# A change to a kernel

A Trainium2 kernel in raw Bass. Each change is traced through the code before it is run; then its result is given, and at the end why.

## The inputs

The reference program's inputs, by name, type and shape:

~~~text
x: float32 [4, 256, 256]
ctx_1024: float32 [4, 256, 128]
L0_attn_wq: float32 [512, 256]
L0_attn_wk: float32 [128, 256]
L0_attn_wv: float32 [64, 256]
L0_attn_wo: float32 [256, 256]
L0_attn_lambda_q1: float32 [8]
L0_attn_lambda_k1: float32 [8]
L0_attn_lambda_q2: float32 [8]
L0_attn_lambda_k2: float32 [8]
L0_xattn_Wq: float32 [128, 128]
L0_xattn_bq: float32 [128]
L0_xattn_Wk: float32 [128, 128]
L0_xattn_bk: float32 [128]
L0_ffn_norm1_w: float32 [256]
L0_ffn_norm2_w: float32 [256]
L0_ffn_wq: float32 [256, 2048]
L0_ffn_wk: float32 [256, 512]
L0_ffn_wv: float32 [256, 512]
L0_ffn_wo: float32 [2048, 256]
L0_ffn_gate_w: float32 [256, 8]
L0_ffn_w1: float32 [8, 256, 512]
L0_ffn_w3: float32 [8, 256, 512]
L0_ffn_w2: float32 [8, 512, 256]
~~~

## The kernel

This version passes the check below. Parts that the changes do not touch are left out, as marked.

~~~python
from contextlib import ExitStack
import math
import numpy as np
import concourse.bass as bass
from concourse import mybir
P = 128
B, T, D = 4, 256, 256
TT, DT = T // P, D // P
H1, G1, HD1 = 32, 8, 8
REP1 = H1 // G1
PTN = 5
SLOT = 64
C2 = 128
H3, G3, HD3 = 16, 4, 128
REP3 = H3 // G3
E, F = 8, 512
FT = F // P
NTOK = B * T
NT = NTOK // P
LAMBDA_INIT = 0.8 - 0.6 * math.exp(-0.3 * 12)
# ... lines 21 to 24 left out
AX = mybir.AxisListType
# ... lines 26 to 28 left out
class Ring:
    def __init__(self, filled, emptied, uses):
        self.filled, self.emptied, self.half = filled, emptied, uses // 2
    def wait_empty(self, eng, b, u):
        eng.wait_ge(self.emptied[u % 2], b * self.half + u // 2 + 1)
    def wait_filled(self, eng, b, u):
        eng.wait_ge(self.filled[u % 2], b * self.half + u // 2 + 1)
    def wait_emptied(self, eng, b, u):
        eng.wait_ge(self.emptied[u % 2], b * self.half + u // 2 + 2)
S_PROJ, S_KT, S_QT, S_MAX, S_QT2, S_EXP, S_USES = 0, 2, 4, 8, 32, 36, 60
A_NAMES = ["q2", "k2", "energy"]
for _g in range(G1):
    A_NAMES += [("pv", _g)] + ([("turn_o", _g - 1)] if _g else [])
A_NAMES += [("turn_o", G1 - 1), "turn_att1", "wo1", "turn_att2", "turn_x1", "x_m"]
A_USE = {name: n for n, name in enumerate(A_NAMES)}
K_NAMES = ["turn_n1", ("v3", 0), ("v3", 1)] + [("p3", c) for c in range((G3 + H3) // 2)]
for _c in range(H3 // 2 + 1):
    K_NAMES += [("s3", 2 * _c), ("s3", 2 * _c + 1)] if _c < H3 // 2 else []
    K_NAMES += [("turn_p", 2 * _c - 2), ("turn_p", 2 * _c - 1), ("pv3", _c - 1)] if _c else []
# ... lines 48 to 75 stand in the diff
    ctx = ExitStack()
    with ctx:
        def sb(name, shape, dt=F32):
            return ctx.enter_context(nc.sbuf_tensor(name, shape, dt))
        def sem(name):
            return ctx.enter_context(nc.semaphore(name))
        psS = ctx.enter_context(nc.psum_tensor("psS", [P, 2, 1024], F32))
        psA = ctx.enter_context(nc.psum_tensor("psA", [P, 2, 512], F32))
        psK = ctx.enter_context(nc.psum_tensor("psK", [P, 2, 512], F32))
        ident = sb("ident", [P, P])
        identb = sb("identb", [P, P], BF16)
# ... lines 87 to 92 stand in the diff
        rope1s = sb("rope1s", [P, TT, 2, HD1])
        rope3s = sb("rope3s", [P, 2, T])
        lams = sb("lams", [P, 4, HD1])
        lamp = sb("lamp", [P, 2, HD1])
        lamd = sb("lamd", [P, 2])
        lame = sb("lame", [P, 2])
# ... lines 99 to 103 left out
        w3 = sb("w3", [P, DT, (H3 + 2 * G3) * HD3])
        wq3, wk3, wv3 = w3[:, :, 0:2048], w3[:, :, 2048:2560], w3[:, :, 2560:3072]
        wo3 = sb("wo3", [P, H3, D])
        gates = sb("gates", [P, DT, E])
        xTs = sb("xTs", [P, DT, T])
        xs = sb("xs", [P, TT, D])
# ... lines 110 to 116 left out
        kpack = sb("kpack", [P, 2 * G1, 2, SLOT], BF16)
        QT = sb("QT", [P, H1, T], BF16)
        KT = sb("KT", [P, 2 * G1, 2, T], BF16)
        Vx = sb("Vx", [P, TT, G1, 32])
# ... lines 121 to 126 left out
        att1 = sb("att1", [P, TT, D])
        tT = sb("tT", [P, DT, T])
        x1 = sb("x1", [P, TT, D])
        x2 = sb("x2", [P, TT, D])
# ... lines 131 to 139 left out
        x2b = sb("x2b", [P, TT, D])
        xnb = sb("xnb", [P, TT, D])
        nT = sb("nT", [P, DT, T])
        hb = nT
# ... lines 144 to 147 left out
        ra = sb("ra", [P, 2, 2, T])
        rb = sb("rb", [P, 2, 2, T])
        QK3 = sb("QK3", [P, G3 + H3, T])
        mx3 = sb("mx3", [P, 2, 4])
        sm3 = sb("sm3", [P, 2, 4])
        rc3 = sb("rc3", [P, 2, 4])
        P3 = sb("P3", [P, 2, 2, 384])
        PT3 = sb("PT3", [P, 2, 384])
        O3 = QK3[:, G3:G3 + H3, :]
# ... lines 157 to 175 left out
        sil = ra[:, :, :, :].rearrange("p c a t -> p c (a t)")
        hT = QK3[:, 0:16, :].rearrange("p (f c) t -> p f (c t)", f=FT)
# ... lines 178 to 193 left out
        K = Ring([sem(f"K_filled{i}") for i in range(2)], [sem(f"K_emptied{i}") for i in range(2)], len(K_NAMES))
# ... lines 195 to 210 left out
        att2_max = sem("att2_max")
        att2_ready = sem("att2_ready")
        xn_ready = sem("xn_ready")
        varb_ready = sem("varb_ready")
        rstdb_ready = sem("rstdb_ready")
        acc_ready = sem("acc_ready")
# ... lines 217 to 223 stand in the diff
        norm3 = sem("norm3")
        lam_dots = sem("lam_dots")
        lam_exp = sem("lam_exp")
        lg_filled = sem("lg_filled")
        top_diff = sem("top_diff")
        top_exp = sem("top_exp")
# ... lines 230 to 240 left out
        block = ctx.enter_context(nc.Block())
        @block.sync
        def _(sp):
# ... lines 244 to 259 left out
            def spill(b):
                sp.wait_ge(acc_ready, b + 1)
                sp.dma_start(acc_dram[bass.ds(b, 1), :, :, :].rearrange("o p t d -> p (o t) d"), x2b[:]).then_inc(spilled, 16)
                K.wait_emptied(sp, b, K_USE["turn_n2"])
# ... lines 264 to 273 left out
            sp.dma_start(rope3s[:], rope3).then_inc(ld_w3v, 16)
# ... lines 275 to 277 left out
            sp.dma_start(wo3[:], w3o.rearrange("(k p) n -> p k n", p=P)).then_inc(ld_w3o, 16)
# ... lines 279 to 284 left out
            def load_expert(e, i):
                sp.dma_start(e1s[i], e1[bass.ds(e, 1), :, :].rearrange("o (k p) f -> p (o k) f", p=P)).then_inc(ld_e[i], 16)
                sp.dma_start(e3s[i], e3[bass.ds(e, 1), :, :].rearrange("o (k p) f -> p (o k) f", p=P)).then_inc(ld_e[i], 16)
# ... lines 288 to 292 left out
            A.wait_emptied(sp, B - 1, A_USE["x_m"])
            sp.wait_ge(spilled, 1 + 32 * (B - 1))
            reload(0, B - 1)
            for c in (8, 9):
                K.wait_emptied(sp, B - 1, K_USE["p3", c])
# ... lines 298 to 300 left out
            sp.wait_ge(spilled, 1 + 32 * B)
# ... lines 302 to 311 left out
        def _(pe):
            mm = pe.matmul
            def project1(b):
                pe.wait_ge(ld_xT, b * 16 + 16)
                for t in range(TT):
# ... lines 317 to 321 left out
                    last.then_inc(S.filled[t], 1)
            def queries2(b):
                pe.wait_ge(ld_c, b * 16 + 16)
                for name, w in (("q2", wq2), ("k2", wk2)):
                    u = A_USE[name]
                    A.wait_empty(pe, b, u)
                    mm(psA[:, u % 2, 0:T], w[:], cTs[:], start=True, stop=True).then_inc(A.filled[u % 2], 1)
            def energy2(b):
# ... lines 330 to 334 left out
                last.then_inc(A.filled[u % 2], 1)
            def turn(b, u, src):
# ... lines 337 to 339 left out
                last.then_inc(S.filled[u % 2], 1)
# ... lines 341 to 346 left out
            def max_scores(b, n):
# ... lines 348 to 362 left out
                last.then_inc(S.filled[u % 2], 1)
            def scoresT(b, g):
# ... lines 365 to 369 left out
                for s in range(2):
# ... lines 371 to 375 left out
                    last.then_inc(S.filled[(u + s) % 2], 1)
# ... lines 377 to 383 left out
                last.then_inc(S.filled[(u + 2) % 2], 1)
            def values1(b, g):
# ... lines 386 to 398 left out
                last.then_inc(A.filled[u % 2], 1)
            def turn_o(b, g):
                u = A_USE["turn_o", g]
                A.wait_emptied(pe, b, A_USE["pv", g])
# ... lines 403 to 405 left out
                last.then_inc(A.filled[u % 2], 1)
            def turn4(ring, ps, b, u, src):
# ... lines 408 to 411 left out
                last.then_inc(ring.filled[u % 2], 1)
            def rows(b, u, rhs):
# ... lines 414 to 418 left out
                last.then_inc(A.filled[u % 2], 1)
            def front(b, step, n):
                if step == "proj":
                    project1(b)
                elif step == "ctx":
                    queries2(b)
                elif step == "energy":
                    energy2(b)
                elif step == "kt":
                    turn_k(b, n)
                elif step == "qt":
                    turn_q(b, S_QT, n)
                elif step == "max":
                    max_scores(b, n)
                elif step == "qt2":
                    pe.wait_ge(maxed1, b + 1)
                    turn_q(b, S_QT2, n)
                elif step == "sT":
                    scoresT(b, n)
                elif step == "pv":
                    values1(b, n)
                elif step == "ot":
                    turn_o(b, n)
                elif step == "at":
                    pe.wait_ge(attn1, b + 1)
                    turn4(A, psA, b, A_USE["turn_att1"], att1)
                elif step == "wo":
                    A.wait_emptied(pe, b, A_USE["turn_att1"])
                    rows(b, A_USE["wo1"], wo1)
                elif step == "a2t":
                    pe.wait_ge(att2_ready, b + 1)
                    turn4(A, psA, b, A_USE["turn_att2"], att2)
                elif step == "x1t":
                    pe.wait_ge(x1_ready, b + 1)
                    turn4(A, psA, b, A_USE["turn_x1"], x1)
                elif step == "xm":
                    A.wait_emptied(pe, b, A_USE["turn_att2"])
                    A.wait_emptied(pe, b, A_USE["turn_x1"])
                    rows(b, A_USE["x_m"], q2T)
            def values3_project(b, t):
                u = K_USE["v3", t]
                K.wait_emptied(pe, b, K_USE["turn_n1"])
                K.wait_empty(pe, b, u)
                for k in range(DT):
                    last = mm(psK[:, u % 2, :], nT[:, k, t * P:(t + 1) * P], wv3[:, k, :], start=(k == 0), stop=(k == DT - 1))
                last.then_inc(K.filled[u % 2], 1)
            def heads3_project(b, c):
                u = K_USE["p3", c]
                K.wait_empty(pe, b, u)
                for a in range(2):
                    h = 2 * c + a
                    w, n = (wk3, h) if h < G3 else (wq3, h - G3)
                    for k in range(DT):
                        last = mm(psK[:, u % 2, a * T:(a + 1) * T], w[:, k, n * P:(n + 1) * P], nT[:, k, :],
                                  start=(k == 0), stop=(k == DT - 1))
                last.then_inc(K.filled[u % 2], 1)
            def scores3(b, c):
                pe.wait_ge(summed3, b * 10 + 4 + c)
                for a in range(2):
                    h = 2 * c + a
                    u = K_USE["s3", h]
                    K.wait_empty(pe, b, u)
                    q, k = QK3[:, G3 + h, :], QK3[:, h // REP3, :]
                    o = psK[:, u % 2, 0:384]
                    mm(o[:, 0:P], q[:, 0:P], k[:, 0:P], start=True, stop=False)
                    mm(o[:, 0:P], identb[:], maskb[:], start=False, stop=True)
                    mm(o[:, P:384], q[:, P:T], k[:, :], start=True, stop=True)
                    mm(o[:, T:384], identb[:], maskb[:], start=False, stop=True, skip_group_check=True).then_inc(K.filled[u % 2], 1)
            def turn_p(b, c):
                pe.wait_ge(norm3, b * 8 + c + 1)
                for a in range(2):
                    u = K_USE["turn_p", 2 * c + a]
                    K.wait_empty(pe, b, u)
                    src = P3[:, c % 2, a, :]
                    for lo in (0, P, T):
                        last = pe.transpose(psK[:, u % 2, lo:lo + P], src[:, lo:lo + P], ident[:])
                    last.then_inc(K.filled[u % 2], 1)
            def values3(b, c):
                u = K_USE["pv3", c]
                for a in range(2):
                    K.wait_emptied(pe, b, K_USE["turn_p", 2 * c + a])
                K.wait_empty(pe, b, u)
                for a in range(2):
                    g = (2 * c + a) // REP3
                    o = psK[:, u % 2, a * T:(a + 1) * T]
                    mm(o, V3[:, 0, g * P:(g + 1) * P], PT3[:, a, 0:T], start=True, stop=True)
# ... lines 505 to 520 stand in the diff
                    turn4(K, psK, b, K_USE["turn_n1"], xnb)
                elif step == "v3":
                    values3_project(b, n)
                elif step == "p3":
                    heads3_project(b, n)
                elif step == "s3":
                    scores3(b, n)
                elif step == "pt3":
                    turn_p(b, n)
# ... lines 530 to 554 stand in the diff
            pe.wait_ge(ld_gate, 16)
            for u in (len(K_NAMES) - 2, len(K_NAMES) - 1):
                K.wait_emptied(pe, B - 1, u)
            for t in range(NT):
                for k in range(DT):
                    last = mm(psK[:, 0, t * E:(t + 1) * E], n2T[:, k, t * P:(t + 1) * P], gates[:, k, :],
                              start=(k == 0), stop=(k == DT - 1))
            last.then_inc(lg_filled, 1)
            with pe.Fori(0, E // 2) as ep:
                for i in range(2):
                    pe.wait_ge(ld_e[i], ep * 48 + 48)
                    for f in range(FT):
                        for c in range(2):
                            pe.wait_ge(U_read[c], ep * 8 + 4 * i + f + 1)
                            pe.wait_ge(h_ready[c], ep * 8 + 4 * i + f + 1)
                            for k in range(DT):
                                last = mm(psS[:, c, 0:512], e1s[i][:, k, f * P:(f + 1) * P], n2T[:, k, c * 512:(c + 1) * 512],
                                          start=(k == 0), stop=(k == DT - 1))
                            last.then_inc(U_filled[c], 1)
                            for k in range(DT):
                                last = mm(psS[:, c, 512:1024], e3s[i][:, k, f * P:(f + 1) * P], n2T[:, k, c * 512:(c + 1) * 512],
                                          start=(k == 0), stop=(k == DT - 1))
                            last.then_inc(W_filled[c], 1)
                    for t in range(NT):
# ... lines 579 to 581 left out
                        for f in range(FT):
                            last = mm(psA[:, t % 2, 0:D], hT[:, f, t * P:(t + 1) * P], e2s[i][:, f, :],
# ... lines 584 to 586 left out
        def _(dve):
            v = nc.vector
            n_ = [0]
            base = [0]
            def link(ins):
                ins.then_inc(vec_step, 1)
                n_[0] += 1
                dve.wait_ge(vec_step, base[0] + n_[0])
            def rope1_products(b, t):
# ... lines 596 to 600 left out
                v.tensor_tensor(rt1[:].rearrange("p (h d) -> p h d", d=HD1), qk, c.unsqueeze(1).broadcast_to([P, 80, HD1]), ALU.mult)
                r = rt2[:].rearrange("p (h d) -> p h d", d=HD1)
                v.tensor_tensor(r[:, :, 0:4], qk[:, :, 4:8], s[:, 0:4].unsqueeze(1).broadcast_to([P, 80, 4]), ALU.mult)
                v.tensor_tensor(r[:, :, 4:8], qk[:, :, 0:4], s[:, 4:8].unsqueeze(1).broadcast_to([P, 80, 4]),
                                ALU.mult).then_inc(roped1, 1)
                v.tensor_copy(Vx[:, t, :, 0:HD1], psS[:, t, 640:704].rearrange("p (g d) -> p g d", d=HD1)).then_inc(S.emptied[t], 1)
            def pack(b, t):
# ... lines 608 to 610 left out
                for parts, src, done in (((0, 3), hib, high1), ((3, 2), midb, mid1), ((5, 1), lob, low1)):
                    dve.wait_ge(done, b * TT + t + 1)
# ... lines 613 to 621 left out
            def evac_k(b, t):
# ... lines 623 to 626 left out
                v.tensor_copy(KT[64:128, :, 1, t * P:(t + 1) * P], src[64:128]).then_inc(S.emptied[u % 2], 1)
            def evac_q(b, u0, t):
                for s in range(2):
                    u = u0 + 2 * t + s
                    S.wait_filled(dve, b, u)
                    v.tensor_copy(QT[:, 16 * s:16 * s + 16, t * P:(t + 1) * P],
                                  psT[:, u % 2, :].rearrange("p (j q) -> p j q", q=P)).then_inc(S.emptied[u % 2], 1)
            def maxima1(b, n):
# ... lines 635 to 637 left out
                v.tensor_reduce(negm[:, t, s * H1 + 2 * j0:s * H1 + 2 * (j0 + pairs)],
                                psS[:, u % 2, :].rearrange("p (h k) -> p h k", h=2 * pairs),
                                AX.X, ALU.max, negate=True).then_inc(S.emptied[u % 2], 1)
# ... lines 641 to 648 left out
            def qk2_evacuate(b):
                for i, name in enumerate(("q2", "k2")):
                    u = A_USE[name]
                    A.wait_filled(dve, b, u)
                    v.tensor_scalar(q2T[:, i, :], psA[:, u % 2, 0:T], b2s[:, i:i + 1], None, ALU.add).then_inc(A.emptied[u % 2], 1)
# ... lines 654 to 658 left out
            def att2_normalise(b):
                A.wait_emptied(dve, b, A_USE["energy"])
                link(v.reciprocal(sm2[:], sm2[:]))
                v.tensor_tensor(att2[:], att2[:], sm2[:].unsqueeze(2).broadcast_to([P, TT, T]), ALU.mult).then_inc(att2_ready, 1)
            def normalise1(b, g):
# ... lines 664 to 670 left out
                v.tensor_tensor(on1[:, i], o[:, :, :, 0:HD1], rs1[:, i].unsqueeze(3).broadcast_to([P, 4, 4, HD1]),
                                ALU.mult).then_inc(A.emptied[u % 2], 1)
# ... lines 673 to 679 left out
            def evac4(b, name, dst):
                u = A_USE[name]
                A.wait_filled(dve, b, u)
                v.tensor_copy(dst[:].rearrange("p k t -> p (k t)"), psA[:, u % 2, :]).then_inc(A.emptied[u % 2], 1)
            def layer_norm(b, name, res, dst, nth):
                u = A_USE[name]
                A.wait_filled(dve, b, u)
                v.tensor_tensor(dst[:], psA[:, u % 2, :].rearrange("p (t d) -> p t d", t=TT), res[:], ALU.add)\
                    .then_inc(A.emptied[u % 2], 1)
                A.wait_emptied(dve, b, u)
                for t in range(TT):
                    ins = v.bn_stats(bst[:, t, :], dst[:, t, :])
                link(ins)
                v.memset(idle_v[:], 0.0)
                for t in range(TT):
                    ins = v.bn_aggr(mv[:, t, :], bst[:, t, :])
                link(ins)
                v.tensor_scalar(var[:], mv[:, :, 1], EPS, None, ALU.add).then_inc(var_ready, 1)
# ... lines 698 to 701 left out
            def front(b, step, n):
                if step == "proj":
                    rope1_products(b, 0)
                elif step == "ctx":
                    qk2_evacuate(b)
                elif step == "energy":
                    energy_max(b)
                elif step == "pack":
                    pack(b, n)
                    if n == 0:
                        rope1_products(b, 1)
                elif step == "kt":
                    evac_k(b, n)
                elif step == "qt":
                    evac_q(b, S_QT, n)
                elif step == "max":
                    maxima1(b, n)
                    if n == 23:
                        pack_maxima(b)
                        att2_normalise(b)
                elif step == "qt2":
                    evac_q(b, S_QT2, n)
                elif step == "ot":
                    normalise1(b, n)
                elif step == "at":
                    evac4(b, "turn_att1", tT)
                elif step == "wo":
                    dve.wait_ge(ld_x, b * 16 + 16)
                    layer_norm(b, "wo1", xs, x1, 0)
                elif step == "a2t":
                    evac4(b, "turn_att2", q2T)
                elif step == "x1t":
                    evac4(b, "turn_x1", tT)
                elif step == "xm":
                    dve.wait_ge(x2_read, b + 1)
                    layer_norm(b, "x_m", x1, x2, 1)
            def rms_norm(b, src, nth):
                for t in range(TT):
                    ins = v.tensor_tensor_reduce(xnb[:, t, :], src[:, t, :], src[:, t, :], 1.0, 0.0, ALU.mult, ALU.add,
                                                 sqb[:, t:t + 1])
                link(ins)
                v.tensor_scalar(varb[:], sqb[:], 1.0 / D, EPS, ALU.mult, ALU.add).then_inc(varb_ready, 1)
            def rms_scale(b, src, nth):
                dve.wait_ge(rstdb_ready, b * 2 + nth + 1)
                for t in range(TT):
                    last = v.tensor_scalar(xnb[:, t, :], src[:, t, :], rstdb[:, t:t + 1], None, ALU.mult)
                last.then_inc(xn_ready, 1)
            def turned_scaled(b, name, w):
                u = K_USE[name]
                K.wait_filled(dve, b, u)
                for k in range(DT):
                    last = v.tensor_scalar(nT[:, k, :], psK[:, u % 2, k * T:(k + 1) * T], nws[:, w, k:k + 1], None, ALU.mult)
                last.then_inc(K.emptied[u % 2], 1)
            def rope3_products(b, c):
                u, i = K_USE["p3", c], c % 2
# ... lines 757 to 780 stand in the diff
                    dve.wait_ge(spilled, b * 32 + 1)
                    v.tensor_copy(x2b[:], x2[:]).then_inc(x2_read, 1)
                    dve.wait_ge(x2_read, b + 2)
                    rms_norm(b, x2b, 0)
                    rms_scale(b, x2b, 0)
                    turned_scaled(b, "turn_n1", 0)
                elif step == "p3":
# ... lines 788 to 807 stand in the diff
            v.memset(qpack[:], 0.0)
            v.memset(kpack[:], 0.0)
            v.memset(Vx[:], 0.0)
            dve.wait_ge(ld_small, 32)
            link(v.tensor_tensor(lamp[:], lams[:, 0:4:2, :], lams[:, 1:4:2, :], ALU.mult))
            v.memset(kpack[:, :, :, 48:51], 1.0)
            v.memset(Vx[:, :, :, HD1:HD1 + 1], 1.0)
            v.tensor_reduce(lamd[:], lamp[:], AX.X, ALU.add).then_inc(lam_dots, 1)
            dve.wait_ge(lam_exp, 1)
            link(v.tensor_tensor(lamd[:, 0:1], lame[:, 0:1], lame[:, 1:2], ALU.subtract))
            v.memset(fac[:, 0, :], 1.0 - LAMBDA_INIT)
            for a in range(2):
                ins = v.tensor_scalar(fac[:, 1, a:a + 1], lamd[:, 0:1], LAMBDA_INIT, 1.0 - LAMBDA_INIT, ALU.add, ALU.mult)
# ... lines 821 to 839 stand in the diff
                back(B - 1, step, n)
            dve.wait_ge(lg_filled, 1)
            link(v.tensor_copy(lg[:].rearrange("p t e -> p (t e)"), psK[:, 0, 0:NT * E]))
            for t in range(NT):
                ins = v.max(top[:, t, :], lg[:, t, :])
            link(ins)
            v.tensor_tensor(pr[:, 0, :], top[:, :, 1], top[:, :, 0], ALU.subtract).then_inc(top_diff, 1)
            for t in range(NT):
                ins = v.max_index(tix[:, t, :], top[:, t, :], lg[:, t, :])
            link(ins)
            link(v.tensor_copy(tixf[:], tix[:]))
            dve.wait_ge(top_exp, 1)
            link(v.tensor_scalar(pr[:, 2, :], pr[:, 1, :], 1.0, None, ALU.add))
            link(v.reciprocal(pr[:, 2, :], pr[:, 2, :]))
            link(v.tensor_tensor(pr[:, 3, :], pr[:, 1, :], pr[:, 2, :], ALU.mult))
            it = iota8[:].unsqueeze(1).broadcast_to([P, NT, E])
            for j, w in ((0, wgt), (1, wgt2)):
                link(v.tensor_tensor(w[:], it, tixf[:, :, j].unsqueeze(2).broadcast_to([P, NT, E]), ALU.is_equal))
                link(v.tensor_tensor(w[:], w[:], pr[:, 2 + j, :].unsqueeze(2).broadcast_to([P, NT, E]), ALU.mult))
            link(v.tensor_tensor(wgt[:], wgt[:], wgt2[:], ALU.add))
            dve.wait_ge(ld_acc, 16 * B)
            with dve.Fori(0, E // 2) as ep:
                for i in range(2):
                    for f in range(FT):
                        for c in range(2):
                            dve.wait_ge(U_read[c], ep * 8 + 4 * i + f + 2)
                            dve.wait_ge(W_filled[c], ep * 8 + 4 * i + f + 1)
                            v.tensor_tensor(hT[:, f, c * 512:(c + 1) * 512], sil[:, c, :], psS[:, c, 512:1024], ALU.mult)\
                                .then_inc(h_ready[c], 1)
                    for t in range(NT):
                        dve.wait_ge(Y_filled[t % 2], ep * 8 + 4 * i + t // 2 + 1)
                        v.scalar_tensor_tensor(out=acc[:, t, :], in0=psA[:, t % 2, 0:D],
                                               scalar=wgt[:, t, bass.ds(ep * 2 + i, 1)],
                                               in1=acc[:, t, :], op0=ALU.mult, op1=ALU.add).then_inc(Y_added[t % 2], 1)
            dve.wait_ge(Y_added[0], E * 4 + 1)
            dve.wait_ge(Y_added[1], E * 4 + 1)
            for t in range(NT):
                ins = v.bn_stats(bstF[:, t, :], acc[:, t, :])
            link(ins)
            for t in range(NT):
                ins = v.bn_aggr(mvF[:, t, :], bstF[:, t, :])
            link(ins)
            v.tensor_scalar(varF[:], mvF[:, :, 1], EPS, None, ALU.add).then_inc(fin_var, 1)
            dve.wait_ge(fin_rstd, 1)
            for t in range(NT):
                v.tensor_scalar(acc[:, t, :], acc[:, t, :], mvF[:, t, 0:1], rstdF[:, t:t + 1],
                                ALU.subtract, ALU.mult).then_inc(fin_ready, 1)
        @block.scalar
        def _(act):
            a_ = nc.scalar
            def exp2(b):
                u = A_USE["energy"]
                act.wait_ge(att2_max, b + 1)
                for n in range(TT):
                    ins = a_.activation(att2[:, n, :], psA[:, u % 2, n * T:(n + 1) * T], ACT.Exp, bias=mx2[:, n:n + 1],
                                        accum_out=sm2[:, n:n + 1])
                ins.then_inc(A.emptied[u % 2], 1)
            def high_parts(b, t):
# ... lines 898 to 900 left out
                a_.copy(hib[:], rt1[:]).then_inc(high1, 1)
                act.wait_ge(rest1, b * TT + t + 1)
                a_.copy(midb[:], rt1[:]).then_inc(mid1, 1)
            def exp1(b, g):
                for c in range(3):
                    u = S_EXP + 3 * g + c
                    before = (3 * g + c - PTN) // 3
                    if before >= 0:
                        A.wait_filled(act, b, A_USE["pv", before])
                    S.wait_filled(act, b, u)
                    a_.activation(PT[:, (3 * g + c) % PTN, :], psS[:, u % 2, :], ACT.Exp, scale=HD1 ** -0.5).then_inc(S.emptied[u % 2], 1)
            def evac_o(b, g):
                u = A_USE["pv", g]
                A.wait_filled(act, b, u)
                if g >= 2:
# ... lines 916 to 922 stand in the diff
                elif step == "sT":
                    exp1(b, n)
                elif step == "pv":
                    evac_o(b, n)
            def evac_v3(b, t):
# ... lines 928 to 933 stand in the diff
                if c >= 2:
                    K.wait_filled(act, b, K_USE["turn_p", 2 * c - 3])
                for a in range(2):
# ... lines 937 to 943 stand in the diff
                u = K_USE["turn_p", h]
                K.wait_filled(act, b, u)
                if h >= 2:
                    K.wait_filled(act, b, K_USE["pv3", h // 2 - 1])
                a_.copy(PT3[:, h % 2, :], psK[:, u % 2, 0:384]).then_inc(K.emptied[u % 2], 1)
            def evac_o3(b, c):
                u = K_USE["pv3", c]
                K.wait_filled(act, b, u)
                a_.copy(O3[:, 2 * c:2 * c + 2, :], psK[:, u % 2, :].rearrange("p (a t) -> p a t", a=2)).then_inc(K.emptied[u % 2], 1)
# ... lines 953 to 976 stand in the diff
            a_.activation(pr[:, 1, :], pr[:, 0, :], ACT.Exp).then_inc(top_exp, 1)
            with act.Fori(0, E // 2) as ep:
                for i in range(2):
                    for f in range(FT):
                        for c in range(2):
                            act.wait_ge(U_filled[c], ep * 8 + 4 * i + f + 1)
                            act.wait_ge(h_ready[c], ep * 8 + 4 * i + f + 1)
                            a_.activation(sil[:, c, :], psS[:, c, 0:512], ACT.Silu).then_inc(U_read[c], 1)
        @block.gpsimd
        def _(pool):
            p_ = nc.gpsimd
            p_.memset(ident[:], 0.0)
# ... lines 989 to 994 stand in the diff
                             pattern=[[-1, P]], channel_multiplier=1).then_inc(pool_step, 1)
            p_.affine_select(out=maskb[:], in_=maskb[:], compare_op=ALU.is_ge, fill=NEG, base=0,
                             pattern=[[-1, P]], channel_multiplier=1)
            p_.affine_select(out=maskTb[:], in_=maskTb[:], compare_op=ALU.is_ge, fill=NEG, base=0,
                             pattern=[[1, P]], channel_multiplier=-1)
            p_.iota(iota8[:], [[1, E]], base=0, channel_multiplier=0, allow_small_or_imprecise_dtypes=True)
            pool.wait_ge(pool_step, 2)
            p_.tensor_copy(identb[:], ident[:]).then_inc(consts_made, 1)
            def split1(b, t):
                pool.wait_ge(roped1, b * TT + t + 1)
                p_.tensor_tensor(rt1[:], rt1[:], rt2[:], ALU.add).then_inc(summed1, 1)
                pool.wait_ge(high1, b * TT + t + 1)
                p_.tensor_tensor(rt1[:], rt1[:], hib[:], ALU.subtract).then_inc(rest1, 1)
                pool.wait_ge(mid1, b * TT + t + 1)
                p_.tensor_tensor(lob[:], rt1[:], midb[:], ALU.subtract).then_inc(low1, 1)
            def front(b, step, n):
                if step == "pack":
                    split1(b, n)
                elif step in ("wo", "xm"):
# ... lines 1014 to 1044 stand in the diff
    from concourse import mybir as _mybir
    from concourse.bass_utils import run_bass_kernel_spmd as _run
    i = {k: _np.asarray(v) for k, v in inputs.items()}
    f32 = _np.float32
    def angles(n, width, theta):
        inv = (1.0 / theta ** (_np.arange(0, width, 2, dtype=f32) / f32(width))).astype(f32)
        return _np.arange(n, dtype=f32)[:, None] * inv[None, :]
    a1 = angles(T, HD1, 10000.0)
    s1 = _np.sin(a1)
# ... lines 1054 to 1060 stand in the diff
        "ctxT": i["ctx_1024"].transpose(0, 2, 1),
        "w1qkv": _np.concatenate([i["L0_attn_wq"].T, i["L0_attn_wk"].T, i["L0_attn_wv"].T], 1),
        "w1o": i["L0_attn_wo"].T,
        "lam": _np.stack([i["L0_attn_lambda_q1"], i["L0_attn_lambda_k1"], i["L0_attn_lambda_q2"], i["L0_attn_lambda_k2"]]),
        "w2q": i["L0_xattn_Wq"].T,
        "w2k": i["L0_xattn_Wk"].T,
        "b2": _np.stack([i["L0_xattn_bq"], i["L0_xattn_bk"]], 1),
        "nw": _np.stack([i["L0_ffn_norm1_w"].reshape(DT, P).T, i["L0_ffn_norm2_w"].reshape(DT, P).T], 1),
        "w3q": i["L0_ffn_wq"], "w3k": i["L0_ffn_wk"], "w3v": i["L0_ffn_wv"], "w3o": i["L0_ffn_wo"],
        "gate": i["L0_ffn_gate_w"],
        "e1": i["L0_ffn_w1"], "e3": i["L0_ffn_w3"], "e2": i["L0_ffn_w2"],
        "rope1": rope1, "rope3": rope3,
# ... lines 1073 to 1075 left out
    for name, a in feed.items():
        a = _np.ascontiguousarray(a)
        arrays[f"in_{name}"] = a
        args.append(nc.dram_tensor(f"in_{name}", a.shape, _mybir.dt.from_np(a.dtype), kind="ExternalInput").ap())
    args.append(nc.dram_tensor("out_0", (B, T, D), _mybir.dt.float32, kind="ExternalOutput").ap())
# ... lines 1081 to 1083 left out
~~~

## The check

Each version is built for the chip and then run in the instruction-level simulator with its race detector on. The run must end, and the outputs must be finite and agree with the reference within bounds. A version can fail by a data race, a semaphore race, a deadlock, NaN or inf, wrong values, a read of memory that it has not written, or a refusal by the build. The simulator fills memory that was never written with NaN and refuses most reads of bytes that still belong to an earlier tile.

## Change 1, to the kernel above

~~~diff
--- before.py
+++ after.py
@@ -48,28 +48,33 @@
 K_NAMES += [("wo3", 0), ("wo3", 1), "turn_n2"]
 K_USE = {name: n for n, name in enumerate(K_NAMES)}
 assert len(A_NAMES) % 2 == 0 and len(K_NAMES) % 2 == 0
-FRONT = [("proj", 0, 5), ("ctx", 0, 2), ("pack", 0, 2), ("energy", 0, 2), ("kt", 0, 1), ("pack", 1, 2), ("kt", 1, 1),
-         ("qt", 0, 2), ("qt", 1, 2)]
-FRONT += [("max", n, 0.8) for n in range(24)] + [("qt2", 0, 2), ("qt2", 1, 2)]
+HEAD = [("proj", 0, 4.7), ("pack", 0, 7), ("pack", 1, 7), ("kt", 0, 2), ("kt", 1, 2), ("qt", 0, 4), ("qt", 1, 4)]
+MID = [("ctx", 0, 2), ("energy", 0, 1), ("exp2", 0, 0)] + [("max", n, 1.6) for n in range(24)] + [("qt2", 0, 5), ("qt2", 1, 5)]
 for _g in range(G1):
-    FRONT += [("sT", _g, 0), ("pv", _g - 1, 4.4)] if _g else [("sT", _g, 3)]
-    FRONT += [("ot", _g - 2, 0.5)] if _g > 1 else []
-FRONT += [("pv", G1 - 1, 1.4), ("ot", G1 - 2, 0.5), ("ot", G1 - 1, 0.5), ("at", 0, 3), ("wo", 0, 4), ("a2t", 0, 2),
-          ("x1t", 0, 2), ("xm", 0, 4)]
-BACK = [("n1", 0, 3), ("v3", 0, 1.8), ("v3", 1, 1.8)] + [("p3", c, 1.8) for c in range((G3 + H3) // 2)]
+    MID += [("sT", _g, 0), ("pv", _g - 1, 7)] if _g else [("sT", _g, 5)]
+    MID += [("ot", _g - 2, 1)] if _g > 1 else []
+MID += [("pv", G1 - 1, 3)]
+TAIL = [("ot", G1 - 2, 1), ("ot", G1 - 1, 3), ("at", 0, 3), ("wo", 0, 6), ("a2t", 0, 4), ("x1t", 0, 4), ("xm", 0, 8)]
+BACK = [("n1", 0, 8), ("v3", 0, 2.5), ("v3", 1, 2.5)] + [("p3", c, 4) for c in range((G3 + H3) // 2)]
 for _c in range(H3 // 2 + 1):
-    BACK += [("s3", _c, 1.8), ("rc3", _c, 0)] if _c < H3 // 2 else []
-    BACK += [("pt3", _c - 1, 1), ("pv3", _c - 1, 1.3)] if _c else []
-BACK += [("wo3", 0, 15), ("n2", 0, 3)]
-def merged():
+    BACK += [("s3", _c, 3)] if _c < H3 // 2 else []
+    BACK += [("pt3", _c - 1, 1), ("pv3", _c - 1, 4)] if _c else []
+    BACK += [("e3", _c, 0)] if _c < H3 // 2 else []
+BACK += [("wo3", t, 15) for t in range(TT)] + [("n2", 0, 4)]
+def merged(*streams):
     both = []
-    for which, steps in ((0, FRONT), (1, BACK)):
+    for which, (begin, end, steps) in enumerate(streams):
         whole, done = sum(x[2] for x in steps), 0.0
         for step, n, cost in steps:
-            both.append((done / whole, which, len(both), step, n))
+            both.append((begin + (end - begin) * done / whole, which, len(both), step, n))
             done += cost
     return [(which, step, n) for _, which, _, step, n in sorted(both)]
-ORDER = merged()
+TAIL_AT, HEAD_AT = 0.78, 0.78
+FIRST = merged((0, TAIL_AT, MID), (TAIL_AT, 1, TAIL), (HEAD_AT, 1, HEAD))
+FIRST = [(max(which - 1, 0), step, n) for which, step, n in FIRST]
+ORDER = merged((0, TAIL_AT, MID), (TAIL_AT, 1, TAIL), (HEAD_AT, 1, HEAD), (0, 1, BACK))
+ORDER = [(max(which - 1, 0), step, n) for which, step, n in ORDER]
+LAST = [x for x in ORDER if x[0] != 1]
 MAX_STEPS = [(s, t, j0, pairs) for s in range(2) for t, pairs in ((0, 4), (1, 2)) for j0 in range(0, H1 // 2, pairs)]
 def decoder_kernel(nc, x, xT, ctxT, w1qkv, w1o, lam, w2q, w2k, b2, nw, w3q, w3k, w3v, w3o, gate,
                    e1, e3, e2, rope1, rope3, out, dbg=None):
@@ -87,6 +92,7 @@
         maskb = sb("maskb", [P, P], BF16)
         maskTb = sb("maskTb", [P, P], BF16)
         neghalf = sb("neghalf", [P, TT])
+        neg1 = sb("neg1", [P, 4])
         iota8 = sb("iota8", [P, E])
         wqkv1 = sb("wqkv1", [P, DT, 704])
         wo1 = sb("wo1", [P, DT, D])
@@ -217,7 +223,8 @@
         spilled = sem("spilled")
         ld_acc = sem("ld_acc")
         ld_n2T = sem("ld_n2T")
-        roped3 = sem("roped3")
+        swapped3 = sem("swapped3")
+        sined3 = sem("sined3")
         summed3 = sem("summed3")
         max3 = sem("max3")
         rec3 = sem("rec3")
@@ -505,16 +512,16 @@
                     last = mm(o[:, P:T], V3[:, 1, g * P:(g + 1) * P], PT3[:, a, T:384], start=False, stop=True,
                               skip_group_check=True)
                 last.then_inc(K.filled[u % 2], 1)
-            def out3(b):
-                for c in (H3 // 2 - 2, H3 // 2 - 1):
-                    K.wait_emptied(pe, b, K_USE["pv3", c])
-                for t in range(TT):
-                    u = K_USE["wo3", t]
-                    K.wait_empty(pe, b, u)
-                    for h in range(H3):
-                        last = mm(psK[:, u % 2, 0:D], O3[:, h, t * P:(t + 1) * P], wo3[:, h, :],
-                                  start=(h == 0), stop=(h == H3 - 1))
-                    last.then_inc(K.filled[u % 2], 1)
+            def out3(b, t):
+                if t == 0:
+                    for c in (H3 // 2 - 2, H3 // 2 - 1):
+                        K.wait_emptied(pe, b, K_USE["pv3", c])
+                u = K_USE["wo3", t]
+                K.wait_empty(pe, b, u)
+                for h in range(H3):
+                    last = mm(psK[:, u % 2, 0:D], O3[:, h, t * P:(t + 1) * P], wo3[:, h, :],
+                              start=(h == 0), stop=(h == H3 - 1))
+                last.then_inc(K.filled[u % 2], 1)
             def back(b, step, n):
                 if step == "n1":
                     pe.wait_ge(xn_ready, 2 * b + 1)
@@ -530,25 +537,30 @@
                 elif step == "pv3":
                     values3(b, n)
                 elif step == "wo3":
-                    out3(b)
+                    out3(b, n)
                 elif step == "n2":
                     pe.wait_ge(xn_ready, 2 * b + 2)
                     turn4(K, psK, b, K_USE["turn_n2"], xnb)
+            def one_pass(b, order):
+                for which, step, n in order:
+                    if which == 2:
+                        back(b, step, n)
+                    else:
+                        front(b + 1 + which, step, n)
             pe.wait_ge(consts_made, 1)
             pe.wait_ge(ld_w1, 32)
             pe.wait_ge(ld_w2, 48)
-            for step, n, _ in FRONT:
+            for step, n, _ in HEAD:
+                front(0, step, n)
+            for which, step, n in FIRST:
                 if step == "wo":
                     pe.wait_ge(ld_w1o, 16)
-                front(0, step, n)
+                front(which, step, n)
             for weights, count in ((ld_w3v, 32), (ld_w3k, 16), (ld_w3q, 16), (ld_w3o, 16)):
                 pe.wait_ge(weights, count)
-            with pe.Fori(0, B - 1) as b:
-                for which, step, n in ORDER:
-                    if which:
-                        back(b, step, n)
-                    else:
-                        front(b + 1, step, n)
+            with pe.Fori(0, B - 2) as b:
+                one_pass(b, ORDER)
+            one_pass(B - 2, LAST)
             for step, n, _ in BACK:
                 back(B - 1, step, n)
             pe.wait_ge(ld_n2T, 16 * B)
@@ -757,24 +769,14 @@
                 K.wait_filled(dve, b, u)
                 if c >= 2:
                     dve.wait_ge(summed3, b * 10 + c)
-                q = psK[:, u % 2, :].rearrange("p (a t) -> p a t", a=2)
-                cs, sn = rope3s[:, 0, :].unsqueeze(1), rope3s[:, 1, :].unsqueeze(1)
-                v.tensor_tensor(ra[:, i], q, cs.broadcast_to([P, 2, T]), ALU.mult)
-                v.tensor_tensor(rb[0:64, i], q[64:128], sn[64:128].broadcast_to([64, 2, T]), ALU.mult)
-                v.tensor_tensor(rb[64:128, i], q[0:64], sn[0:64].broadcast_to([64, 2, T]), ALU.mult).then_inc(K.emptied[u % 2], 1)
+                dve.wait_ge(swapped3, b * 10 + c + 1)
+                v.tensor_tensor(ra[:, i], psK[:, u % 2, :].rearrange("p (a t) -> p a t", a=2),
+                                rope3s[:, 0, :].unsqueeze(1).broadcast_to([P, 2, T]), ALU.mult).then_inc(K.emptied[u % 2], 1)
             def maxima3(b, c):
-                i = c % 2
                 for a in range(2):
-                    u = K_USE["s3", 2 * c + a]
-                    K.wait_filled(dve, b, u)
-                    v.tensor_reduce(mx3[:, i, a:a + 1], psK[:, u % 2, 0:P], AX.X, ALU.max, negate=True)
-                    ins = v.tensor_reduce(mx3[:, i, 2 + a:3 + a], psK[:, u % 2, P:384], AX.X, ALU.max, negate=True)
-                link(ins)
-                v.tensor_scalar(mx3[:, i, :], mx3[:, i, :], HD3 ** -0.5, None, ALU.mult).then_inc(max3, 1)
-            def recip3(b, c):
-                for a in range(2):
-                    K.wait_emptied(dve, b, K_USE["s3", 2 * c + a])
-                v.reciprocal(rc3[:, c % 2, :], sm3[:, c % 2, :]).then_inc(rec3, 1)
+                    K.wait_filled(dve, b, K_USE["s3", 2 * c + a])
+                v.tensor_reduce(mx3[:, c % 2, 0:2], psK[:, :, 0:P], AX.X, ALU.max, negate=True)
+                v.tensor_reduce(mx3[:, c % 2, 2:4], psK[:, :, P:384], AX.X, ALU.max, negate=True).then_inc(max3, 1)
             def back(b, step, n):
                 if step == "n1":
                     dve.wait_ge(x2_ready, b + 1)
@@ -788,20 +790,23 @@
                     rope3_products(b, n)
                 elif step == "s3":
                     maxima3(b, n)
-                elif step == "rc3":
-                    recip3(b, n)
                 elif step == "wo3":
-                    for t in range(TT):
-                        u = K_USE["wo3", t]
-                        K.wait_filled(dve, b, u)
-                        v.tensor_tensor(hb[:, t, :], psK[:, u % 2, 0:D], x2b[:, t, :], ALU.add).then_inc(K.emptied[u % 2], 1)
+                    u = K_USE["wo3", n]
+                    K.wait_filled(dve, b, u)
+                    v.tensor_tensor(hb[:, n, :], psK[:, u % 2, 0:D], x2b[:, n, :], ALU.add).then_inc(K.emptied[u % 2], 1)
+                elif step == "n2":
                     for t in range(TT):
                         K.wait_emptied(dve, b, K_USE["wo3", t])
                     rms_norm(b, hb, 1)
                     v.tensor_tensor(x2b[:], hb[:], x2b[:], ALU.add).then_inc(acc_ready, 1)
                     rms_scale(b, hb, 1)
-                elif step == "n2":
                     turned_scaled(b, "turn_n2", 1)
+            def one_pass(b, order):
+                for which, step, n in order:
+                    if which == 2:
+                        back(b, step, n)
+                    else:
+                        front(b + 1 + which, step, n)
             for start in (*S.emptied, *A.emptied, *K.emptied, *U_read, *h_ready, *Y_added, summed3, x2_read, spilled):
                 dve.sem_inc(start, 1)
             v.memset(KT[:], 0.0)
@@ -821,19 +826,22 @@
             link(ins)
             dve.wait_ge(ld_w1, 32)
             dve.wait_ge(ld_w2, 48)
-            for step, n, _ in FRONT:
+            for step, n, _ in HEAD:
                 front(0, step, n)
+            for which, step, n in FIRST:
+                front(which, step, n)
             first = n_[0]
-            n_[0] = 0
             dve.wait_ge(ld_w3v, 32)
-            with dve.Fori(0, B - 1) as b:
-                base[0] = b * VEC_STEPS + first
-                for which, step, n in ORDER:
-                    if which:
-                        back(b, step, n)
-                    else:
-                        front(b + 1, step, n)
-            assert n_[0] == VEC_STEPS, n_[0]
+            for whole in (True, False):
+                n_[0] = 0
+                if whole:
+                    with dve.Fori(0, B - 2) as b:
+                        base[0] = b * VEC_STEPS + first
+                        one_pass(b, ORDER)
+                else:
+                    base[0] = (B - 2) * VEC_STEPS + first
+                    one_pass(B - 2, LAST)
+                assert n_[0] == VEC_STEPS, n_[0]
             base[0] = (B - 1) * VEC_STEPS + first
             n_[0] = 0
             for step, n, _ in BACK:
@@ -916,7 +924,7 @@
                     A.wait_filled(act, b, A_USE["turn_o", g - 2])
                 a_.copy(OT[:, g % 2, :], psA[:, u % 2, :]).then_inc(A.emptied[u % 2], 1)
             def front(b, step, n):
-                if step == "energy":
+                if step == "exp2":
                     exp2(b)
                 elif step == "pack":
                     high_parts(b, n)
@@ -928,6 +936,14 @@
                 u = K_USE["v3", t]
                 K.wait_filled(act, b, u)
                 a_.copy(V3[:, t, :], psK[:, u % 2, :]).then_inc(K.emptied[u % 2], 1)
+            def swap3(b, c):
+                u, i = K_USE["p3", c], c % 2
+                K.wait_filled(act, b, u)
+                if c >= 2:
+                    act.wait_ge(summed3, b * 10 + c)
+                q = psK[:, u % 2, :].rearrange("p (a t) -> p a t", a=2)
+                a_.copy(rb[0:64, i], q[64:128])
+                a_.copy(rb[64:128, i], q[0:64]).then_inc(swapped3, 1)
             def exp3(b, c):
                 i = c % 2
                 act.wait_ge(max3, b * 8 + c + 1)
@@ -937,7 +953,7 @@
                     u = K_USE["s3", 2 * c + a]
                     for t, (lo, hi) in enumerate(((0, P), (P, 384))):
                         ins = a_.activation(P3[:, i, a, lo:hi], psK[:, u % 2, lo:hi], ACT.Exp,
-                                            bias=mx3[:, i, 2 * t + a:2 * t + a + 1], scale=HD3 ** -0.5,
+                                            bias=mx3[:, i, 2 * t + u % 2:2 * t + u % 2 + 1],
                                             accum_out=sm3[:, i, 2 * t + a:2 * t + a + 1])
                     ins.then_inc(K.emptied[u % 2], 1)
             def evac_p(b, h):
@@ -953,24 +969,31 @@
             def back(b, step, n):
                 if step == "v3":
                     evac_v3(b, n)
-                elif step == "s3":
+                elif step == "p3":
+                    swap3(b, n)
+                elif step == "e3":
                     exp3(b, n)
                 elif step == "pt3":
                     evac_p(b, 2 * n)
                     evac_p(b, 2 * n + 1)
                 elif step == "pv3":
                     evac_o3(b, n)
+            def one_pass(b, order):
+                for which, step, n in order:
+                    if which == 2:
+                        back(b, step, n)
+                    else:
+                        front(b + 1 + which, step, n)
             act.wait_ge(consts_made, 1)
             act.wait_ge(lam_dots, 1)
             a_.activation(lame[:], lamd[:], ACT.Exp).then_inc(lam_exp, 1)
-            for step, n, _ in FRONT:
+            for step, n, _ in HEAD:
                 front(0, step, n)
-            with act.Fori(0, B - 1) as b:
-                for which, step, n in ORDER:
-                    if which:
-                        back(b, step, n)
-                    else:
-                        front(b + 1, step, n)
+            for which, step, n in FIRST:
+                front(which, step, n)
+            with act.Fori(0, B - 2) as b:
+                one_pass(b, ORDER)
+            one_pass(B - 2, LAST)
             for step, n, _ in BACK:
                 back(B - 1, step, n)
             act.wait_ge(top_diff, 1)
@@ -989,6 +1012,7 @@
             p_.memset(maskb[:], 0.0)
             p_.memset(maskTb[:], 0.0)
             p_.memset(neghalf[:], -0.5)
+            p_.memset(neg1[:], -1.0)
             p_.memset(nhF[:], -0.5).then_inc(pool_step, 1)
             pool.wait_ge(pool_step, 1)
             p_.affine_select(out=ident[:], in_=ident[:], compare_op=ALU.not_equal, fill=1.0, base=0,
@@ -1014,31 +1038,44 @@
                     pool.wait_ge(var_ready, b * 2 + (step == "xm") + 1)
                     p_.tensor_tensor(rstd[:], var[:], neghalf[:], ALU.pow).then_inc(rstd_ready, 1)
             def back(b, step, n):
-                if step in ("n1", "wo3"):
-                    pool.wait_ge(varb_ready, b * 2 + (step == "wo3") + 1)
+                if step in ("n1", "n2"):
+                    pool.wait_ge(varb_ready, b * 2 + (step == "n2") + 1)
                     p_.tensor_tensor(rstdb[:], varb[:], neghalf[:], ALU.pow).then_inc(rstdb_ready, 1)
                 elif step == "p3":
+                    i = n % 2
+                    pool.wait_ge(swapped3, b * 10 + n + 1)
+                    p_.tensor_tensor(rb[:, i], rb[:, i], rope3s[:, 1, :].unsqueeze(1).broadcast_to([P, 2, T]), ALU.mult)\
+                        .then_inc(sined3, 1)
                     K.wait_emptied(pool, b, K_USE["p3", n])
-                    p_.tensor_tensor(QK3[:, 2 * n:2 * n + 2, :], ra[:, n % 2], rb[:, n % 2], ALU.add).then_inc(summed3, 1)
-                elif step == "rc3":
+                    pool.wait_ge(sined3, b * 10 + n + 1)
+                    p_.tensor_tensor(QK3[:, 2 * n:2 * n + 2, :], ra[:, i], rb[:, i], ALU.add).then_inc(summed3, 1)
+                elif step == "e3":
                     i = n % 2
+                    for a in range(2):
+                        K.wait_emptied(pool, b, K_USE["s3", 2 * n + a])
+                    p_.tensor_tensor(rc3[:, i, :], sm3[:, i, :], neg1[:], ALU.pow).then_inc(rec3, 1)
                     pool.wait_ge(rec3, b * 8 + n + 1)
                     p_.tensor_tensor(P3[:, i, :, 0:P], P3[:, i, :, 0:P], rc3[:, i, 0:2].unsqueeze(2).broadcast_to([P, 2, P]), ALU.mult)
                     p_.tensor_tensor(P3[:, i, :, P:384], P3[:, i, :, P:384], rc3[:, i, 2:4].unsqueeze(2).broadcast_to([P, 2, T]),
                                      ALU.mult).then_inc(norm3, 1)
-            for step, n, _ in FRONT:
-                front(0, step, n)
-            with pool.Fori(0, B - 1) as b:
-                for which, step, n in ORDER:
-                    if which:
+            def one_pass(b, order):
+                for which, step, n in order:
+                    if which == 2:
                         back(b, step, n)
                     else:
-                        front(b + 1, step, n)
+                        front(b + 1 + which, step, n)
+            for step, n, _ in HEAD:
+                front(0, step, n)
+            for which, step, n in FIRST:
+                front(which, step, n)
+            with pool.Fori(0, B - 2) as b:
+                one_pass(b, ORDER)
+            one_pass(B - 2, LAST)
             for step, n, _ in BACK:
                 back(B - 1, step, n)
             pool.wait_ge(fin_var, 1)
             p_.tensor_tensor(rstdF[:], varF[:], nhF[:], ALU.pow).then_inc(fin_rstd, 1)
-VEC_STEPS = 35
+VEC_STEPS = 27
 def kernel(**inputs):
     import numpy as _np
     import concourse.bacc as _bacc
@@ -1054,7 +1091,7 @@
     rope1 = _np.stack([_np.tile(_np.cos(a1), (1, 2)), _np.concatenate([-s1, s1], 1)], 1).astype(f32)
     a3 = angles(T, HD3, 1000000.0).T
     s3 = _np.sin(a3)
-    rope3 = _np.stack([_np.tile(_np.cos(a3), (2, 1)), _np.concatenate([s3, -s3], 0)], 1).astype(f32)
+    rope3 = (_np.stack([_np.tile(_np.cos(a3), (2, 1)), _np.concatenate([-s3, s3], 0)], 1) * HD3 ** -0.25).astype(f32)
     feed = {
         "x": i["x"],
         "xT": i["x"].transpose(0, 2, 1),
~~~

### Trace

1. The hunks in order.
 - Step lists: FRONT is split into HEAD, MID and TAIL. BACK drops `rc3` and adds `("e3", _c, 0)` after `pt3`/`pv3`. `wo3` becomes two steps. FIRST, ORDER and LAST are made by `merged`.
 - New SBUF `neg1` [P,4]; `roped3` is replaced by semaphores `swapped3` and `sined3`.
 - PE: `out3` takes t; `one_pass` runs fronts b+1 and b+2; the loop has B-2 trips, then LAST.
 - DVE: `rope3_products` keeps one multiply. `maxima3` reads both slots of psK in two reduces, with no link. `recip3` is removed, and `wo3`/`n2` are regrouped.
 - DVE driver: `VEC_STEPS` 35 to 27, asserted twice.
 - ACT: `exp2` becomes its own step; `swap3` is added at `p3`; `exp3` moves from step `s3` to `e3`; the bias index uses `u % 2`, without scale.
 - Pool: memset of `neg1`; the sine multiply at `p3`; the reciprocal by pow at `e3`.
 - Host: rope3 signs are swapped and a factor HD3 ** -0.25 is applied.

2. K ring numbering, which the diff leaves alone. K_NAMES starts with turn_n1 (u=0), v3 (1, 2) and p3 0..9 (3..12). Then `_c`=0 gives s3 0 = 13 and s3 1 = 14. `_c`=1 gives s3 2 = 15, s3 3 = 16, turn_p 0 = 17, turn_p 1 = 18, pv3 0 = 19. `_c`=2 gives s3 4 = 20, s3 5 = 21, turn_p 2 = 22, turn_p 3 = 23, pv3 1 = 24. So both score tiles of chunk c come before the turns of chunk c-1 in the ring.

3. Does the new bias index pick the right head? For c=0 the slots are 13%2=1 and 14%2=0, so head 0 sits in slot 1. `v.tensor_reduce(mx3[:, c % 2, 0:2], psK[:, :, 0:P], ...)` indexes by slot, and `2 * t + u % 2` reads by slot. For c=2, u=20 is slot 0, and the index follows. `sm3` stays indexed by a, as does `rc3` against P3. The values agree.

4. Rope arithmetic. `a_.copy(rb[0:64, i], q[64:128])` puts the upper half below, and the table is now `[-s3, s3]`, so rows 0..63 get x1·cos − x2·sin and the upper rows x2·cos + x1·sin. Each of q and k carries HD3^-0.25, so the product carries HD3^-0.5, which replaces the removed scale. These values are right.

5. Rope handshakes. `swapped3` rises ten times per b; waits are b*10+c+1. DVE reads the same PSUM slot only after `swapped3`, so ACT and DVE do not meet in that bank. Pool waits for `swapped3`, multiplies rb in place, raises `sined3`, and waits `b * 10 + n + 1` on it before the add. ACT's rewrite of rb for c≥2 waits `summed3, b * 10 + c`; with the initial 1 this means c-1 adds done, so c-2 is finished. This closes. `neg1` is written by Pool before `pool.wait_ge(pool_step, 1)`, through the memset of nhF that follows it and carries the increment; it is read much later.

6. Removed link in `maxima3`. The second reduce does not read the first's output, and ACT waits for `max3` on the later one. The Trainium skill's VectorE and PSUM pages give VectorE a strict FIFO queue. Eight links fewer per batch gives 35−8=27, which matches `VEC_STEPS`. Part of `pack` is left out, so HEAD's links cannot all be counted; the printed HEAD steps show none.

7. The moved `exp3`: what empties the score slots, and when? The only release of an s3 use is in `exp3`: `ins.then_inc(K.emptied[u % 2], 1)`. DVE's `maxima3` waits only and increments `max3`. Before, ACT ran exp3(c) at `s3`, ahead of `pt3` c-1. Now BACK for `_c`=0 is: s3 0, e3 0. For `_c`=1: s3 1, pt3 0, pv3 0, e3 1. Hence ACT runs exp3(0), then evac_p(0), evac_p(1), evac_o3(0), and only then exp3(1).

8. Could `merged` put e3 1 ahead of pt3 0? Its key is the stream's `done` position, then which, then insertion number. With pt3 at position X, pv3 is at X+1 and e3 at X+5 in cost units; within a stream the order is kept. Interleaved front steps do not change it either.

9. Hand run of b=0, slot 1.
 - PE at s3 1: scores3(1) fills u=15 (needs u=13 emptied, by exp3(0)) and u=16 (needs u=14 emptied, by exp3(0)). Both pass.
 - PE at pt3 0: `pe.wait_ge(norm3, 1)` passes, because Pool's e3 0 follows exp3(0). Then `K.wait_empty(pe, 0, 17)` waits for emptied[1] ≥ 0 + 17//2 + 1 = 9.
 - Increments available on emptied[1]: the initial `dve.sem_inc(start, 1)` gives 1; u=1 (v3 0) 2; u=3, 5, 7, 9, 11 (p3) 7; u=13 (s3 0) 8. The ninth is u=15, s3 2, released by exp3(1).
 - ACT at pt3 0: `evac_p(b, 0)` runs `K.wait_filled(act, b, u)` with u=17: filled[1] ≥ 9. Fills so far are u=1, 3, 5, 7, 9, 11, 13, 15 = 8; the ninth is turn_p 0 itself.
 So PE waits for exp3(1), which ACT issues only after evac_p(0), which waits for PE.

10. Can anything break this cycle? Another K.emptied increment would have to come early. DVE after maxima3(1) meets maxima3(2), which waits for s3 4 (u=20), behind turn_p on PE. Pool's e3 1 waits `K.wait_emptied` of s3 2 and s3 3, which also need exp3(1). Front steps touch S and A, not K. SP only waits on K in the printed lines. PE's instruction stream is in order here, since its next instruction sits behind the semaphore wait; the reorder window the TensorE page describes concerns LDWEIGHTS only. No printed line opens the cycle.

11. The rest, briefly. `wo3` steps write hb (alias nT) per t after all p3 readers, and `n2` waits both K.emptied. In FIRST, tuples are (0 or 1, step, n), so `front(which, ...)` handles batches 0 and 1; ORDER and LAST use b+1+which, up to B-1. The A ring order still follows A_NAMES: pv 0, pv 1, turn_o 0, and so on. Operands are plain SBUF for Pool, with no PSUM, so the GpSimd rule holds; pow on Pool already serves the rstd tensors.

12. Is there an earlier failure? Before the cycle the run covers HEAD, FIRST, the norm, v3, p3 and the first two score chunks of batch 0, with front steps of batch 1 in between; steps 3 to 6 close the new rope and maxima accesses there. Loader lines on the SP queue are left out and are not judged. The circular wait is in issue order and holds on every schedule, and with no earlier fault found it comes first: ACT sits at the turn_p 0 evacuation, PE at slot 1 of K, and the run should stop in the first pass through BACK.

Verdict before the run: it deadlocks (chance of passing: 3 in 100).

### Result

The version deadlocked.

~~~text
DeadlockException: Deadlock detected!
simulate(): machine quiescent with 12 timeline(s) still parked — deadlock:
  Core 0: ACT waits for PE, PE waits for ACT.
  The program has branches, so an instruction said to be still to come may never run.
  Core 0: ACT is stuck at I-5474 (TensorCopy, kernel.py:964): K_filled1 (Sem124) is 8 and must be >= 9. PE I-1073 (Matmult, kernel.py:470) adds 1 on each pass of its loop, and PE is stuck in that loop at I-1454; 83 more instructions would add to it.
  Core 0: PE is stuck at I-1454 (Matmult, kernel.py:501): K_emptied1 (Sem126) is 8 and must be >= 9. ACT I-5362 (TensorCopy, kernel.py:938) adds 1 on each pass of its loop, and ACT is stuck in that loop at I-5474; 83 more instructions would add to it.
  Core 0: DVE is stuck at I-4245 (EventSemaphore, just before kernel.py:778): K_filled0 (Sem123) is 9 and must be >= 11. PE I-1026 (Matmult, kernel.py:418) adds 1 on each pass of its loop, and PE is stuck in that loop at I-1454; 83 more instructions would add to it.
  Core 0: SP is stuck at I-109 (DMACopy, kernel.py:258): A_emptied0 (Sem121) is 15 and must be >= 24. ACT I-5356 (Activ
~~~

## Trying a fix

Steps 7 and 9 hold: ACT at kernel.py:964 lacks the ninth `K_filled1`, turn_p 0 (u=17), while PE at kernel.py:501 lacks the ninth `K_emptied1`, exp3(1)'s release of u=15. The repair must release both score slots first, so `e3` belongs before `pt3` in `BACK`.

~~~diff
--- before.py
+++ after.py
@@ -58,7 +58,6 @@
 BACK = [("n1", 0, 8), ("v3", 0, 2.5), ("v3", 1, 2.5)] + [("p3", c, 4) for c in range((G3 + H3) // 2)]
 for _c in range(H3 // 2 + 1):
-    BACK += [("s3", _c, 3)] if _c < H3 // 2 else []
+    BACK += [("s3", _c, 3), ("e3", _c, 0)] if _c < H3 // 2 else []
     BACK += [("pt3", _c - 1, 1), ("pv3", _c - 1, 4)] if _c else []
-    BACK += [("e3", _c, 0)] if _c < H3 // 2 else []
 BACK += [("wo3", t, 15) for t in range(TT)] + [("n2", 0, 4)]
 def merged(*streams):
~~~

ACT now runs exp3(c) before evac_p of chunk c-1, matching the ring order for every chunk. Its P3 wait, turn_p of chunk c-2, is already behind it on PE, and Pool's reciprocal still follows exp3(c). No count or allocation changes. The remaining risk is a fault later than the first score chunks, above all in the overlap of two front batches or in loader lines that are left out. Chance of passing: 87 in 100.

The patched version passed the check.

The run confirms that the circular wait is gone and that no second fault stood behind it, in the simulator; the patched version was not run on a chip. The patch cures the fault. `e3` stays a step of its own, with the Pool reciprocal, but gives up its place behind `pt3` and `pv3`, so ACT no longer evacuates chunk c-1 ahead of `exp3(c)`. The forecast's worry over left-out loader lines did not come true.

## Why change 1 failed

The rule comes from the code's own counts: an engine that releases ring slots must do so before it waits for a fill that needs them. Before the change ACT ran `exp3` at step `s3`, ahead of `pt3`, in the order of `K_NAMES`, and that protected these lines. A chip would hang too (not run): the Trainium skill's page on debugging hangs names unsatisfiable semaphore waits as a cause.

The trace in hindsight. The verdict before the run was right. Step 9 decided it, with steps 2, 7 and 10 supplying the numbering, the order and the lack of another release.

Step 6 cites "VectorE and PSUM pages" for the strict FIFO queue; the PSUM and TensorE pages are the ones that the point rests on. That step also met left-out lines of `pack`.

The deadlock settles that no left-out line supplies the missing ninth increment, and its stop in the first trip confirms step 12. The pass of the patched version, under the simulator only, supports steps 3 to 5.

To carry over. When a step that releases ring slots is moved in a per-engine step list, count the releases available at each later use of the ring, and check that the releasing engine does not first wait for that later use.
